# A change to a kernel

A Trainium2 kernel in raw Bass. Each change is traced through the code before it is run; then its result is given, and at the end why.

## The inputs

From the reference program:

~~~python
kernel_name = 'mk_xattn_seq_d1_seqx_r2_e184a8'
~~~

The reference program's inputs, by name, type and shape:

~~~text
x: float32 [2, 2048, 640]
ctx_2048: float32 [2, 154, 1024]
L0_xattn_Wq: float32 [640, 640]
L0_xattn_Wk: float32 [640, 1024]
L0_xattn_Wv: float32 [640, 1024]
L0_xattn_Wk_ip: float32 [640, 1024]
L0_xattn_Wv_ip: float32 [640, 1024]
L0_xattn_Wo: float32 [640, 640]
L0_xattn_bo: float32 [640]
~~~

## The kernel

This version passes the check below.

~~~python
from contextlib import ExitStack
import numpy as np
import concourse.bass as bass
from concourse import mybir
ACT = mybir.ActivationFunctionType
ALU = mybir.AluOpType
AXIS = mybir.AxisListType
F32 = mybir.dt.float32
F32R = mybir.dt.float32r
P = 128
BATCHES, SEQ, C, CTX_C = 2, 2048, 640, 1024
HEADS, KEYS, BRANCHES = 20, 77, 2
D = C // HEADS
SCALE = float(np.float32(1.0) / np.sqrt(np.float32(D)))
GROUP = P // D
GROUPS = C // P
CTX_CHUNKS = CTX_C // P
N = 256
SUB = N // P
TILES = BATCHES * SEQ // N
STEPS = TILES // BATCHES
UNITS = TILES * GROUPS
BLK = GROUP * KEYS
SHIFT_ROW = 3 * D
STACK = SHIFT_ROW + BRANCHES
MAXES = SUB * BRANCHES
A_ITEMS = MAXES + 1
SPREAD_LAG = 5
OUT_LAG = 10
HALF = D // 2
PIECES = [(0, 1), (1, 2), (2, 4), (4, 6), (6, 8)]
DMA = 16
class Unit:
    def __init__(self, t, c):
        carry, c = divmod(c, GROUPS * BATCHES)
        self.t, self.c = t + carry, c
        self.batch, self.g = divmod(c, GROUPS)
        self.slot = c % 2
        self.fixed = isinstance(self.t, int)
    def plus(self, k):
        return Unit(self.t, self.c + k)
    def tile_plus(self, k):
        return Unit(self.t, self.c - self.g + k * GROUPS)
    def number(self, scale=1, plus=0):
        return self.t * (GROUPS * BATCHES * scale) + (self.c * scale + plus)
    def tile(self, scale=1, plus=0):
        return self.t * (BATCHES * scale) + (self.batch * scale + plus)
    def uses_of_slot(self, scale=1):
        return self.t * (GROUPS * BATCHES // 2 * scale) + (self.c // 2 + 1) * scale
    def exists(self):
        return not self.fixed or 0 <= self.t < STEPS
def wait(eng, sem, value):
    if not isinstance(value, int) or value > 0:
        eng.wait_ge(sem, value)
def build(nc, x_d, ctx_d, wq_d, wk_d, wv_d, wo_d, bo_d, out_d):
    with ExitStack() as stack:
        def sbuf(name, shape, dt=F32, scope=stack):
            return scope.enter_context(nc.sbuf_tensor(name, shape, dt))
        def psum(name):
            return stack.enter_context(nc.psum_tensor(name, [P, 512], F32))
        def sem(name):
            return stack.enter_context(nc.semaphore(name))
        wq_hi = sbuf("wq_hi", [P, GROUPS, C], F32R)
        wo_hi = sbuf("wo_hi", [P, GROUPS, C], F32R)
        with ExitStack() as raw:
            wq_raw = sbuf("wq_raw", [P, GROUPS, C], scope=raw)
            wo_raw = sbuf("wo_raw", [P, GROUPS, C], scope=raw)
        wq_lo = sbuf("wq_lo", [P, GROUPS, C], F32R)
        wo_lo = sbuf("wo_lo", [P, GROUPS, C], F32R)
        k_stack = sbuf("k_stack", [P, BRANCHES, HEADS, BATCHES, KEYS], F32R)
        k_diag = sbuf("k_diag", [P, BRANCHES, GROUPS, BATCHES, GROUP, KEYS], F32R)
        v = sbuf("v", [P, BRANCHES, BATCHES, C])
        bo = sbuf("bo", [P, GROUPS])
        ident = sbuf("ident", [P, P])
        sum_first = sbuf("sum_first", [P, D])
        sum_one = sbuf("sum_one", [P, 2 * D])
        low_rows = sbuf("low_rows", [P, 1])
        spread = sbuf("spread", [P, BRANCHES * GROUPS, GROUP, D], F32R)
        x_raw = sbuf("x_raw", [P, GROUPS, N])
        x_hi = sbuf("x_hi", [P, BATCHES, GROUPS, N], F32R)
        x_lo = sbuf("x_lo", [P, BATCHES, GROUPS, N], F32R)
        q_hi = sbuf("q_hi", [P, 2, N], F32R)
        q_stack = sbuf("q_stack", [P, 2, GROUP, N], F32R)
        row_max = sbuf("row_max", [P, 2, SUB, BRANCHES * GROUP])
        max_rows = sbuf("max_rows", [BRANCHES * GROUP, 2, N], F32R)
        with ExitStack() as before:
            stage = [sbuf(f"stage{i}", [P, CTX_CHUNKS * C], scope=before) for i in range(BRANCHES)]
            ctx = sbuf("ctx", [P, CTX_CHUNKS, BRANCHES, BATCHES, KEYS], scope=before)
        probs = sbuf("probs", [P, GROUP, BRANCHES * N])
        scaled = sbuf("scaled", [P, 2, BRANCHES * N])
        attn_hi = sbuf("attn_hi", [P, BATCHES, GROUPS, N], F32R)
        pv_sb = sbuf("pv_sb", [P, GROUPS, BRANCHES * N])
        attn_lo = sbuf("attn_lo", [P, BATCHES, GROUPS, N], F32R)
        res = sbuf("res", [P, GROUPS, N])
        inv = sbuf("inv", [P, N])
        inv_hi = sbuf("inv_hi", [P, N], F32R)
        inv_parts = sbuf("inv_parts", [P, N], F32R)
        y = sbuf("y", [P, 2, N])
        v_chan = [stage[0][:, (GROUP + 2) * BRANCHES * N + br * GROUPS * BATCHES * KEYS:][:, 0:GROUPS * BATCHES * KEYS]
                  .rearrange("p (g n) -> p g n", g=GROUPS) for br in range(BRANCHES)]
        q_ps = psum("q_ps")
        x_ps = psum("x_ps")
        a_ps = [psum("a_ps0"), psum("a_ps1")]
        b_ps = [psum("b_ps0"), psum("b_ps1")]
        pv_ps = psum("pv_ps")
        sum_ps = psum("sum_ps")
        x_loaded = sem("x_loaded")
        wq_loaded, wo_loaded = sem("wq_loaded"), sem("wo_loaded")
        bo_loaded = sem("bo_loaded")
        ctx_loaded = [sem(f"ctx_loaded{n}") for n in range(len(PIECES))]
        wk_loaded = [[sem(f"wk_loaded{br}_{n}") for n in range(len(PIECES))] for br in range(BRANCHES)]
        wv_loaded = [[sem(f"wv_loaded{br}_{n}") for n in range(len(PIECES))] for br in range(BRANCHES)]
        wq_hi_done, wq_lo_done = sem("wq_hi_done"), sem("wq_lo_done")
        wo_hi_done, wo_lo_done = sem("wo_hi_done"), sem("wo_lo_done")
        zeroed = sem("zeroed")
        consts = sem("consts")
        low_rows_done = sem("low_rows_done")
        shift_done = sem("shift_done")
        k_acc = sem("k_acc")
        k_hi_done = sem("k_hi_done")
        k_lo_done = sem("k_lo_done")
        k_copied = [sem(f"k_copied{n}") for n in range(2)]
        v_acc = sem("v_acc")
        v_kept = [sem(f"v_kept{n}") for n in range(2)]
        v_turned = sem("v_turned")
        v_done = [sem(f"v_done{n}") for n in range(2)]
        v_zeroed = sem("v_zeroed")
        probs_zeroed = sem("probs_zeroed")
        x_hi_done, x_lo_done = sem("x_hi_done"), sem("x_lo_done")
        q_acc = sem("q_acc")
        q_hi_done = sem("q_hi_done")
        q_top_done = sem("q_top_done")
        q_low_done = sem("q_low_done")
        q_third = [sem(f"q_third{s}") for s in range(2)]
        a_ready, a_drained = sem("a_ready"), sem("a_drained")
        max_in = [sem(f"max_in{s}") for s in range(2)]
        b_ready, b_drained = sem("b_ready"), sem("b_drained")
        pv_ready = sem("pv_ready")
        pv_drained = sem("pv_drained")
        inv_done = sem("inv_done")
        sums_kept = sem("sums_kept")
        inv_spread = sem("inv_spread")
        out_ready = sem("out_ready")
        scaled_done = sem("scaled_done")
        y_done = sem("y_done")
        y_added = sem("y_added")
        last_added = sem("last_added")
        attn_done = sem("attn_done")
        attn_hi_done, attn_lo_done = sem("attn_hi_done"), sem("attn_lo_done")
        res_loaded = [sem(f"res_loaded{m}") for m in range(GROUPS)]
        stored = sem("stored")
        INV_STEPS = 3
        K_ITEMS = BRANCHES * GROUPS
        k_banks = [a_ps, b_ps]
        v_banks = [[pv_ps, sum_ps], b_ps]
        turn_banks = [x_ps, pv_ps, sum_ps]
        def group_cols(g):
            return slice(g // 2 * BATCHES * KEYS, (g // 2 + 1) * BATCHES * KEYS)
        LAST = Unit(STEPS - 1, GROUPS)
        last_spread = [sum_ps, pv_ps]
        last_out = [*a_ps, *b_ps, q_ps]
        LAST_CHUNKS = [LAST.plus(m) for m in range(-GROUPS, GROUPS)]
        def last_place(c):
            return x_raw[:, c.g, :] if c.number() >= LAST.number() else res[:, c.g, :]
        block = stack.enter_context(nc.Block())
        def stages(emit):
            def pair(t):
                for c in range(GROUPS * BATCHES):
                    emit(Unit(t, c))
            pair(0)
            with emit.engine.Fori(1, STEPS - 1) as t:
                pair(t)
            pair(STEPS - 1)
        @block.sync
        def _(sp):
            def pieces(weights, br, loaded, with_ctx=False):
                w = stage[br][:].rearrange("p (k c) -> p k c", k=CTX_CHUNKS)
                for n, (first, end) in enumerate(PIECES):
                    if with_ctx:
                        sp.dma_start(ctx[:, first:end], ctx_d[:, first:end]).then_inc(ctx_loaded[n], DMA)
                    sp.dma_start(w[:, first:end], weights[br, :, first:end]).then_inc(loaded[br][n], DMA)
            pieces(wk_d, 0, wk_loaded, with_ctx=True)
            pieces(wk_d, 1, wk_loaded)
            sp.dma_start(wq_raw[:], wq_d).then_inc(wq_loaded, DMA)
            sp.dma_start(x_raw[:], x_d[0, 0]).then_inc(x_loaded, DMA)
            sp.dma_start(bo[:], bo_d).then_inc(bo_loaded, DMA)
            sp.wait_ge(k_acc, 1)
            pieces(wv_d, 0, wv_loaded)
            sp.wait_ge(k_acc, 2)
            pieces(wv_d, 1, wv_loaded)
            sp.dma_start(wo_raw[:], wo_d).then_inc(wo_loaded, DMA)
            sp.wait_ge(x_lo_done, 1)
            sp.dma_start(x_raw[:], x_d[0, 1]).then_inc(x_loaded, DMA)
            def maxima(u):
                wait(sp, a_drained, u.number(A_ITEMS, A_ITEMS))
                for br in range(BRANCHES):
                    sp.dma_start(q_stack[SHIFT_ROW + br:SHIFT_ROW + br + 1, u.slot].bitcast(F32),
                                 max_rows[br * GROUP:(br + 1) * GROUP, u.slot, :].bitcast(F32)).then_inc(max_in[u.slot], DMA)
            def store(c):
                wait(sp, y_added, c.number(1, 1))
                sp.dma_start(out_d[c.t, c.batch, :, c.g, :], res[:, c.g, :]).then_inc(stored, DMA)
            def load_residual(c):
                wait(sp, stored, c.number(DMA, (1 - GROUPS) * DMA))
                if c.fixed and c.number() == 0:
                    sp.wait_ge(v_acc, BRANCHES)
                sp.dma_start(res[:, c.g, :], x_d[c.t, c.batch, :, c.g, :]).then_inc(res_loaded[c.g], DMA)
            def third_block(u):
                wait(sp, q_top_done, u.number(1, 1))
                sp.dma_start(q_stack[2 * D:3 * D, u.slot].bitcast(F32),
                             q_stack[0:D, u.slot].bitcast(F32)).then_inc(q_third[u.slot], DMA)
            def emit(u):
                ahead = u.tile_plus(2)
                if u.plus(1).exists():
                    maxima(u.plus(1))
                if u.plus(2).exists():
                    third_block(u.plus(2))
                if u.plus(-OUT_LAG).exists():
                    store(u.plus(-OUT_LAG))
                if u.plus(GROUPS - OUT_LAG).exists():
                    load_residual(u.plus(GROUPS - OUT_LAG))
                if u.g == 2 and ahead.exists():
                    wait(sp, x_lo_done, u.tile(1, 2))
                    sp.dma_start(x_raw[:], x_d[ahead.t, ahead.batch]).then_inc(x_loaded, DMA)
            third_block(Unit(0, 0))
            maxima(Unit(0, 0))
            third_block(Unit(0, 1))
            emit.engine = sp
            stages(emit)
            for n, c in enumerate(LAST_CHUNKS):
                sp.wait_ge(last_added, n + 1)
                sp.dma_start(out_d[c.t, c.batch, :, c.g, :], last_place(c)).then_inc(stored, DMA)
            sp.wait_ge(stored, TILES * GROUPS * DMA)
        @block.gpsimd
        def _(pool):
            nc.gpsimd.memset(ident[:], 0.0).then_inc(consts, 1)
            pool.wait_ge(consts, 1)
            nc.gpsimd.affine_select(out=ident[:], in_=ident[:], compare_op=ALU.not_equal, fill=1.0, base=0,
                                    pattern=[[-1, P]], channel_multiplier=1).then_inc(consts, 1)
            nc.gpsimd.memset(sum_one[:], 0.0).then_inc(consts, 1)
            nc.gpsimd.memset(sum_first[:], 1.0).then_inc(consts, 1)
            pool.wait_ge(consts, 4)
            nc.gpsimd.memset(sum_one[:, D - 1:2 * D:HALF], 1.0).then_inc(consts, 1)
            for c in (0, HALF):
                nc.gpsimd.memset(sum_first[:, c + 1:c + BRANCHES * GROUPS], 0.0).then_inc(consts, 1)
            nc.gpsimd.memset(k_diag[:, 1].bitcast(F32), 0.0).then_inc(zeroed, 1)
            nc.gpsimd.memset(spread[:].bitcast(F32), 0.0).then_inc(consts, 1)
            for step, row in enumerate((0, HALF)):
                pool.wait_ge(consts, 8 + step)
                nc.gpsimd.affine_select(out=spread[:], in_=spread[:], compare_op=ALU.not_equal, fill=1.0, base=-row,
                                        pattern=[[-1, BRANCHES * GROUPS], [-D, GROUP], [0, D]],
                                        channel_multiplier=1).then_inc(consts, 1)
            def split_x(u):
                wait(pool, x_hi_done, u.tile(1, 1))
                nc.gpsimd.tensor_tensor(x_lo[:, u.batch], x_raw[:], x_hi[:, u.batch].bitcast(F32),
                                        ALU.subtract).then_inc(x_lo_done, 1)
            def add_branches(u):
                wait(pool, scaled_done, u.number(1, 1))
                s = u.slot
                nc.gpsimd.tensor_tensor(scaled[:, s, 0:N], scaled[:, s, 0:N], scaled[:, s, N:2 * N],
                                        ALU.add).then_inc(attn_done, 1)
            def attn_low(u):
                wait(pool, attn_hi_done, u.number(1, 1))
                nc.gpsimd.tensor_tensor(attn_lo[:, u.batch, u.g, :], scaled[:, u.slot, 0:N], attn_hi[:, u.batch, u.g, :].bitcast(F32),
                                        ALU.subtract).then_inc(attn_lo_done, 1)
            def add_residual(c):
                wait(pool, y_done, c.number(1, 1))
                wait(pool, res_loaded[c.g], c.tile(DMA, DMA))
                nc.gpsimd.tensor_tensor(res[:, c.g, :], y[:, c.slot, :], res[:, c.g, :], ALU.add).then_inc(y_added, 1)
            def emit(u):
                ahead, norm, chunk = u.tile_plus(1), u.plus(-1 - SPREAD_LAG), u.plus(-OUT_LAG)
                if norm.exists():
                    add_branches(norm)
                    attn_low(norm)
                if u.g == 1 and ahead.exists() and not (u.fixed and u.number() == 1):
                    split_x(ahead)
                if chunk.exists():
                    add_residual(chunk)
            split_x(Unit(0, 0))
            split_x(Unit(0, GROUPS))
            emit.engine = pool
            stages(emit)
            add_branches(LAST.plus(-1))
            attn_low(LAST.plus(-1))
            add_branches(LAST)
            for g in range(GROUPS):
                if g + 1 < GROUPS:
                    add_branches(LAST.plus(g + 1))
                attn_low(LAST.plus(g))
        @block.scalar
        def _(act):
            def q_high(u):
                wait(act, q_acc, u.number(1, 1))
                wait(act, a_ready, u.number(A_ITEMS, -A_ITEMS))
                wait(act, q_low_done, u.number(1, -1))
                nc.scalar.activation(q_hi[:, u.slot, :], q_ps[:, 0:N], ACT.Copy).then_inc(q_hi_done, 1)
            def q_top(u, heads):
                wait(act, b_ready, u.number(GROUP, -GROUP))
                wait(act, q_hi_done, u.number(1, 1))
                for j in heads:
                    done = nc.scalar.activation(q_stack[0:D, u.slot, j, :],
                                                q_hi[j * D:(j + 1) * D, u.slot, :].bitcast(F32), ACT.Copy)
                    if j == GROUP - 1:
                        done.then_inc(q_top_done, 1)
            def exp(u, j):
                wait(act, b_ready, u.number(GROUP, j + 1))
                if j == 0:
                    wait(act, pv_ready, u.number())
                nc.scalar.activation(probs[0:KEYS, j, :], b_ps[j % 2][0:KEYS, :], ACT.Exp).then_inc(b_drained, 1)
            def keep_pv(u):
                wait(act, pv_ready, u.number(1, 1))
                wait(act, scaled_done, u.number(1, 1 - SPREAD_LAG))
                nc.scalar.activation(pv_sb[:, u.g, :], pv_ps[:], ACT.Copy).then_inc(pv_drained, 1)
            def split_x(u):
                wait(act, x_loaded, u.tile(DMA, DMA))
                wait(act, q_acc, u.number(1, -GROUPS))
                nc.scalar.activation(x_hi[:, u.batch], x_raw[:], ACT.Copy).then_inc(x_hi_done, 1)
            def keep_sums(u):
                wait(act, pv_ready, u.number(1, GROUPS))
                wait(act, inv_done, u.tile(INV_STEPS))
                nc.scalar.activation(inv[:], sum_ps[:, 0:N], ACT.Copy).then_inc(sums_kept, 1)
            def add_bias(c):
                wait(act, out_ready, c.number(1, 1))
                nc.scalar.activation(y[:, c.slot, :], x_ps[:, 0:N], ACT.Identity, bias=bo[:, c.g:c.g + 1]).then_inc(y_done, 1)
            def attn_high(u):
                wait(act, attn_done, u.number(1, 1))
                nc.scalar.activation(attn_hi[:, u.batch, u.g, :], scaled[:, u.slot, 0:N], ACT.Copy).then_inc(attn_hi_done, 1)
            def emit(u):
                before, ahead, nxt = u.tile_plus(-1), u.tile_plus(2), u.plus(2)
                norm, chunk = u.plus(-1 - SPREAD_LAG), u.plus(-OUT_LAG)
                exp(u, 0)
                exp(u, 1)
                if u.plus(-1).exists():
                    keep_pv(u.plus(-1))
                if u.g == 0 and before.exists():
                    keep_sums(before)
                exp(u, 2)
                if norm.exists():
                    attn_high(norm)
                exp(u, 3)
                if nxt.exists():
                    q_high(nxt)
                    q_top(nxt, range(GROUP))
                if chunk.exists():
                    add_bias(chunk)
                if u.g == GROUPS - 1 and ahead.exists():
                    split_x(ahead)
                if u.fixed and u.number() == 0:
                    split_x(Unit(0, GROUPS))
                if u.fixed and u.number() in range(GROUPS):
                    weight_high(wo_hi[:, u.g], wo_raw[:, u.g], wo_loaded, wo_hi_done)
            def weight_high(hi, raw, loaded, done):
                act.wait_ge(loaded, DMA)
                nc.scalar.activation(hi, raw, ACT.Copy).then_inc(done, 1)
            def keys_high(item):
                br, g = divmod(item, GROUPS)
                act.wait_ge(k_acc, br + 1)
                if g >= 2:
                    act.wait_ge(k_lo_done, item - 1)
                for j in range(GROUP):
                    rows = slice(j * D, (j + 1) * D)
                    done = nc.scalar.activation(
                        k_diag[rows, br, g, :, j, :],
                        k_banks[br][g % 2][rows, group_cols(g)].rearrange("p (b n) -> p b n", b=BATCHES),
                        ACT.Copy, scale=SCALE)
                done.then_inc(k_hi_done, 1)
                act.wait_ge(k_hi_done, item + 1)
                for j in range(GROUP):
                    nc.scalar.activation(k_stack[0:D, br, g * GROUP + j],
                                         k_diag[j * D:(j + 1) * D, br, g, :, j, :].bitcast(F32),
                                         ACT.Copy).then_inc(k_copied[0], 1)
            def keep_v(br):
                act.wait_ge(v_acc, br + 1)
                nc.scalar.activation(v_chan[br][:, 0::2],
                                     v_banks[br][0][:, 0:3 * BATCHES * KEYS].rearrange("p (g n) -> p g n", g=3),
                                     ACT.Copy).then_inc(v_kept[0], 1)
            def place_v(item):
                br, g = divmod(item, GROUPS)
                act.wait_ge(v_turned, item + 1)
                nc.scalar.activation(v[0:KEYS, br, :, g * P:(g + 1) * P],
                                     turn_banks[item % 3][0:KEYS, 0:BATCHES * P].rearrange("p (b c) -> p b c", b=BATCHES),
                                     ACT.Copy).then_inc(v_done[0], 1)
            act.wait_ge(zeroed, 2)
            for item in range(GROUPS):
                keys_high(item)
            weight_high(wq_hi[:], wq_raw[:], wq_loaded, wq_hi_done)
            split_x(Unit(0, 0))
            for item in range(GROUPS, K_ITEMS):
                keys_high(item)
            keep_v(0)
            q_high(Unit(0, 0))
            q_top(Unit(0, 0), range(GROUP))
            act.wait_ge(v_zeroed, 1)
            for item in range(0, GROUPS, 2):
                place_v(item)
            keep_v(1)
            q_high(Unit(0, 1))
            for item in range(GROUPS + 1, K_ITEMS, 2):
                place_v(item)
            q_top(Unit(0, 1), range(GROUP))
            act.wait_ge(probs_zeroed, 1)
            act.wait_ge(bo_loaded, DMA)
            emit.engine = act
            stages(emit)
            keep_pv(LAST.plus(GROUPS - 1))
            keep_sums(LAST)
            for g in range(-1, GROUPS):
                attn_high(LAST.plus(g))
        @block.vector
        def _(dve):
            nc.vector.memset(k_diag[:, 0].bitcast(F32), 0.0).then_inc(zeroed, 1)
            nc.vector.memset(k_stack[SHIFT_ROW:STACK].bitcast(F32), 1.0).then_inc(shift_done, 1)
            nc.vector.memset(v[64:P], 0.0).then_inc(v_zeroed, 1)
            dve.wait_ge(consts, 2)
            nc.vector.tensor_reduce(low_rows[:], ident[:].rearrange("p (j d) -> p j d", j=GROUP)[:, :, HALF:], AXIS.XY,
                                    ALU.add, negate=True).then_inc(low_rows_done, 1)
            dve.wait_ge(shift_done, 1)
            for br in range(BRANCHES):
                pick = ident[SHIFT_ROW:STACK, SHIFT_ROW + br:SHIFT_ROW + br + 1]
                nc.vector.tensor_scalar(k_stack[SHIFT_ROW:STACK, br], k_stack[SHIFT_ROW:STACK, br].bitcast(F32),
                                        pick, -1.0, ALU.mult, ALU.mult).then_inc(shift_done, 1)
            def weight_low(hi, raw, lo, hi_done, count, done):
                dve.wait_ge(hi_done, count)
                nc.vector.tensor_tensor(lo, raw, hi.bitcast(F32), ALU.subtract).then_inc(done, 1)
            def q_low(u):
                wait(dve, q_hi_done, u.number(1, 1))
                wait(dve, b_ready, u.number(GROUP, -GROUP))
                for j in range(GROUP):
                    rows = slice(j * D, (j + 1) * D)
                    done = nc.vector.tensor_tensor(q_stack[D:2 * D, u.slot, j, :], q_ps[rows, 0:N],
                                                   q_hi[rows, u.slot, :].bitcast(F32), ALU.subtract)
                done.then_inc(q_low_done, 1)
            def max_piece(u, k):
                item = u.number(A_ITEMS, k)
                sub, br = divmod(k, BRANCHES)
                wait(dve, a_ready, u.number(A_ITEMS, k + 1))
                bank = a_ps[(u.c * A_ITEMS + k) % 2]
                nc.vector.tensor_reduce(row_max[:, u.slot, sub, br * GROUP:(br + 1) * GROUP],
                                        bank[:, 0:BLK].rearrange("p (j n) -> p j n", j=GROUP), AXIS.X,
                                        ALU.max).then_inc(a_drained, 1)
            def max_turned(u):
                wait(dve, a_ready, u.number(A_ITEMS, A_ITEMS))
                wait(dve, max_in[u.slot], u.uses_of_slot(BRANCHES * DMA) - BRANCHES * DMA)
                nc.vector.tensor_copy(max_rows[:, u.slot, :],
                                      a_ps[(u.c * A_ITEMS + MAXES) % 2][0:BRANCHES * GROUP, 0:N]).then_inc(a_drained, 1)
            def invert_sums(u):
                wait(dve, sums_kept, u.tile(1, 1))
                nc.vector.reciprocal(inv[:], inv[:]).then_inc(inv_done, 1)
                wait(dve, inv_spread, u.number())
                wait(dve, inv_done, u.tile(INV_STEPS, 1))
                nc.vector.tensor_copy(inv_hi[:], inv[:]).then_inc(inv_done, 1)
                wait(dve, inv_done, u.tile(INV_STEPS, 2))
                nc.vector.scalar_tensor_tensor(out=inv_parts[:], in0=inv_hi[:].bitcast(F32), scalar=low_rows[:],
                                               in1=inv[:], op0=ALU.mult, op1=ALU.add).then_inc(inv_done, 1)
            def normalise(u, bank=x_ps):
                wait(dve, inv_spread, u.number(1, 1))
                wait(dve, pv_drained, u.number(1, 1))
                wait(dve, attn_lo_done, u.number(1, -1))
                nc.vector.tensor_tensor(scaled[:, u.slot, :], bank[:], pv_sb[:, u.g, :],
                                        ALU.mult).then_inc(scaled_done, 1)
            def finish_last(c):
                bank = last_out[c.g] if c.number() >= LAST.number() else x_ps
                dve.wait_ge(out_ready, c.number(1, 1))
                if bank is x_ps:
                    dve.wait_ge(res_loaded[c.g], c.tile(DMA, DMA))
                nc.vector.scalar_tensor_tensor(out=last_place(c), in0=bank[:, 0:N], scalar=bo[:, c.g:c.g + 1],
                                               in1=last_place(c), op0=ALU.add, op1=ALU.add).then_inc(last_added, 1)
            def emit(u):
                norm, nxt = u.plus(-1 - SPREAD_LAG), u.plus(1)
                if norm.exists():
                    normalise(norm)
                if nxt.exists():
                    for k in range(MAXES):
                        max_piece(nxt, k)
                    max_turned(nxt)
                if u.g == 0 and u.tile_plus(-1).exists():
                    invert_sums(u.tile_plus(-1))
                if u.plus(2).exists():
                    q_low(u.plus(2))
                if u.fixed and u.number() in range(GROUPS):
                    weight_low(wo_hi[:, u.g], wo_raw[:, u.g], wo_lo[:, u.g], wo_hi_done, u.g + 1, wo_lo_done)
            def keys_low(item):
                br, g = divmod(item, GROUPS)
                dve.wait_ge(k_hi_done, item + 1)
                for j in range(GROUP):
                    rows = slice(j * D, (j + 1) * D)
                    done = nc.vector.scalar_tensor_tensor(
                        out=k_stack[2 * D:3 * D, br, g * GROUP + j],
                        in0=k_banks[br][g % 2][rows, group_cols(g)].rearrange("p (b n) -> p b n", b=BATCHES),
                        scalar=SCALE, in1=k_diag[rows, br, g, :, j, :].bitcast(F32), op0=ALU.mult, op1=ALU.subtract)
                done.then_inc(k_lo_done, 1)
                for j in range(GROUP):
                    nc.vector.tensor_copy(k_stack[D:2 * D, br, g * GROUP + j],
                                          k_diag[j * D:(j + 1) * D, br, g, :, j, :].bitcast(F32)).then_inc(k_copied[1], 1)
            def keep_v(br):
                dve.wait_ge(v_acc, br + 1)
                nc.vector.tensor_copy(v_chan[br][:, 1::2],
                                      v_banks[br][1][:, 0:2 * BATCHES * KEYS].rearrange("p (g n) -> p g n", g=2)
                                      ).then_inc(v_kept[1], 1)
            def place_v(item):
                br, g = divmod(item, GROUPS)
                dve.wait_ge(v_turned, item + 1)
                nc.vector.tensor_copy(v[0:KEYS, br, :, g * P:(g + 1) * P],
                                      turn_banks[item % 3][0:KEYS, 0:BATCHES * P].rearrange("p (b c) -> p b c", b=BATCHES)
                                      ).then_inc(v_done[1], 1)
            for item in range(GROUPS):
                keys_low(item)
            weight_low(wq_hi[:], wq_raw[:], wq_lo[:], wq_hi_done, 1, wq_lo_done)
            for item in range(GROUPS, K_ITEMS):
                keys_low(item)
            keep_v(0)
            q_low(Unit(0, 0))
            nc.vector.memset(probs[64:P], 0.0).then_inc(probs_zeroed, 1)
            for k in range(MAXES):
                max_piece(Unit(0, 0), k)
            dve.wait_ge(v_zeroed, 1)
            max_turned(Unit(0, 0))
            for item in range(1, GROUPS, 2):
                place_v(item)
            keep_v(1)
            for item in range(GROUPS, K_ITEMS, 2):
                place_v(item)
            q_low(Unit(0, 1))
            dve.wait_ge(bo_loaded, DMA)
            dve.wait_ge(low_rows_done, 1)
            emit.engine = dve
            stages(emit)
            normalise(LAST.plus(-1))
            invert_sums(LAST)
            for g in range(GROUPS):
                finish_last(LAST_CHUNKS[g])
                normalise(LAST.plus(g), last_spread[g % 2])
            for c in LAST_CHUNKS[GROUPS:]:
                finish_last(c)
        @block.tensor
        def _(pe):
            PASSES = 3
            def three_pass(out, hi, lo, moving_hi, moving_lo):
                passes = [(hi, moving_hi), (lo, moving_hi), (hi, moving_lo)]
                steps = [(*p, k) for p in passes for k in range(GROUPS - 1)] + [(*p, GROUPS - 1) for p in passes]
                for n, (w, m, k) in enumerate(steps):
                    yield lambda w=w, m=m, k=k, n=n: nc.tensor.matmul(
                        out, w(k), m(k), start=(n == 0), stop=(n == len(steps) - 1), skip_group_check=True)
            def project_q(u):
                cols = slice(u.g * P, (u.g + 1) * P)
                steps = list(three_pass(q_ps[:, 0:N], lambda k: wq_hi[:, k, cols], lambda k: wq_lo[:, k, cols],
                                        lambda k: x_hi[:, u.batch, k, :], lambda k: x_lo[:, u.batch, k, :]))
                def first():
                    if u.g == 0:
                        wait(pe, x_lo_done, u.tile(1, 1))
                    wait(pe, q_low_done, u.number())
                    steps[0]()
                return [first, *steps[1:-1], lambda: steps[-1]().then_inc(q_acc, 1)]
            def max_scores(u, k):
                sub, br = divmod(k, BRANCHES)
                if k == 0:
                    wait(pe, q_hi_done, u.number(1, 1))
                wait(pe, a_drained, u.number(A_ITEMS, k - 1))
                nc.tensor.matmul(a_ps[(u.c * A_ITEMS + k) % 2][:, 0:BLK], q_hi[:, u.slot, sub * P:(sub + 1) * P],
                                 k_diag[:, br, u.g, u.batch].rearrange("p j n -> p (j n)"),
                                 start=True, stop=True).then_inc(a_ready, 1)
            def turn_maxima(u):
                wait(pe, a_drained, u.number(A_ITEMS, MAXES))
                for sub in range(SUB):
                    done = nc.tensor.transpose(
                        a_ps[(u.c * A_ITEMS + MAXES) % 2][0:BRANCHES * GROUP, sub * P:(sub + 1) * P],
                        row_max[:, u.slot, sub, :], ident[:])
                done.then_inc(a_ready, 1)
            def scores(u, j):
                if j == 0:
                    wait(pe, q_low_done, u.number(1, 1))
                    wait(pe, q_third[u.slot], u.uses_of_slot(DMA))
                    wait(pe, max_in[u.slot], u.uses_of_slot(BRANCHES * DMA))
                wait(pe, b_drained, u.number(GROUP, j - 1))
                for br in range(BRANCHES):
                    done = nc.tensor.matmul(b_ps[j % 2][0:KEYS, br * N:(br + 1) * N],
                                            k_stack[0:STACK, br, u.g * GROUP + j, u.batch, :],
                                            q_stack[0:STACK, u.slot, j, :], start=True, stop=True)
                done.then_inc(b_ready, 1)
            def row_sums(u):
                wait(pe, b_drained, u.number(GROUP, GROUP))
                if u.g == 0:
                    wait(pe, sums_kept, u.tile())
                for br in range(BRANCHES):
                    c = BRANCHES * u.g + br
                    first = c == 0
                    for j in range(GROUP):
                        nc.tensor.matmul(sum_ps[j * D:(j + 1) * D, 0:N],
                                         sum_first[:] if first else sum_one[:, D - 1 - c:2 * D - 1 - c],
                                         probs[:, j, br * N:(br + 1) * N], start=first,
                                         stop=(c == BRANCHES * GROUPS - 1), skip_group_check=True)
            def weigh_values(u):
                wait(pe, pv_drained, u.number())
                for br in range(BRANCHES):
                    for j in range(GROUP):
                        h = u.g * GROUP + j
                        done = nc.tensor.matmul(pv_ps[j * D:(j + 1) * D, br * N:(br + 1) * N],
                                                v[:, br, u.batch, h * D:(h + 1) * D],
                                                probs[:, j, br * N:(br + 1) * N], start=True, stop=True)
                done.then_inc(pv_ready, 1)
            def spread_matmuls(u, bank):
                for br in range(BRANCHES):
                    sel = spread[:, BRANCHES * u.g + br].rearrange("p j d -> p (j d)")
                    done = nc.tensor.matmul(bank[:, br * N:(br + 1) * N], sel, inv_parts[:], start=True, stop=True)
                done.then_inc(inv_spread, 1)
            def spread_inverse(u):
                if u.g == 0:
                    wait(pe, inv_done, u.tile(INV_STEPS, INV_STEPS))
                wait(pe, scaled_done, u.number())
                wait(pe, y_done, u.number(1, 1 + SPREAD_LAG - OUT_LAG))
                spread_matmuls(u, x_ps)
            def project_out(c):
                cols = slice(c.g * P, (c.g + 1) * P)
                steps = list(three_pass(x_ps[:, 0:N], lambda k: wo_hi[:, k, cols], lambda k: wo_lo[:, k, cols],
                                        lambda k: attn_hi[:, c.batch, k, :], lambda k: attn_lo[:, c.batch, k, :]))
                needs = {0: (attn_hi_done, GROUPS - 1), 2 * (GROUPS - 1): (attn_lo_done, GROUPS - 1),
                         PASSES * (GROUPS - 1): (attn_hi_done, GROUPS), PASSES * GROUPS - 1: (attn_lo_done, GROUPS)}
                def run(n):
                    if n == 0:
                        wait(pe, scaled_done, c.number(1, OUT_LAG - SPREAD_LAG))
                        if c.fixed and c.number() > LAST_CHUNKS[0].number():
                            pe.wait_ge(last_added, c.number() - LAST_CHUNKS[0].number())
                    if c.g == 0 and n in needs:
                        part, count = needs[n]
                        wait(pe, part, c.number(1, count))
                    done = steps[n]()
                    if n == len(steps) - 1:
                        done.then_inc(out_ready, 1)
                return [lambda n=n: run(n) for n in range(len(steps))]
            def end_last_tiles():
                def spread_last(g):
                    if g == 0:
                        pe.wait_ge(inv_done, LAST.tile(INV_STEPS, INV_STEPS))
                    elif g == 1:
                        pe.wait_ge(pv_drained, UNITS)
                    else:
                        pe.wait_ge(scaled_done, LAST.number(1, g - 1))
                    spread_matmuls(LAST.plus(g), last_spread[g % 2])
                def grow(k):
                    chunks = [(last_out[m][:, 0:N], slice(m * P, (m + 1) * P)) for m in range(GROUPS)]
                    pe.wait_ge(attn_hi_done, LAST.number(1, k + 1))
                    for out, cols in chunks:
                        for w in (wo_hi, wo_lo):
                            nc.tensor.matmul(out, w[:, k, cols], attn_hi[:, LAST.batch, k, :],
                                             start=(k == 0 and w is wo_hi), stop=False, skip_group_check=True)
                    pe.wait_ge(attn_lo_done, LAST.number(1, k + 1))
                    for out, cols in chunks:
                        done = nc.tensor.matmul(out, wo_hi[:, k, cols], attn_lo[:, LAST.batch, k, :], start=False,
                                                stop=(k == GROUPS - 1), skip_group_check=True)
                        if k == GROUPS - 1:
                            done.then_inc(out_ready, 1)
                for g in range(GROUPS):
                    run(project_out(LAST_CHUNKS[g]))
                    spread_last(g)
                    if g >= 2:
                        grow(g - 2)
                grow(GROUPS - 2)
                grow(GROUPS - 1)
            def run(steps):
                for step in steps:
                    step()
            def emit(u):
                nxt, norm, chunk = u.plus(1), u.plus(-SPREAD_LAG), u.plus(-OUT_LAG)
                q = project_q(u.plus(2)) if u.plus(2).exists() else []
                def find_max(k):
                    if nxt.exists():
                        max_scores(nxt, k) if k < MAXES else turn_maxima(nxt)
                find_max(0)
                find_max(1)
                scores(u, 0)
                scores(u, 1)
                run(q[:5])
                find_max(2)
                scores(u, 2)
                find_max(3)
                run(q[5:7])
                scores(u, 3)
                run(q[7:10])
                find_max(MAXES)
                run(q[10:])
                if chunk.exists():
                    run(project_out(chunk))
                row_sums(u)
                if norm.exists() and norm.g > 0:
                    spread_inverse(norm)
                weigh_values(u)
                if norm.exists() and norm.g == 0:
                    spread_inverse(norm)
                if u.fixed and u.number() == OUT_LAG - 1:
                    pe.wait_ge(wo_lo_done, GROUPS)
            def project_ctx(banks, weights_loaded, br, chunks, done_sem):
                w = stage[br][:].rearrange("p (k c) -> p k c", k=CTX_CHUNKS)
                for k in chunks:
                    for n, (first, _) in enumerate(PIECES):
                        if k == first:
                            pe.wait_ge(ctx_loaded[n], DMA)
                            pe.wait_ge(weights_loaded[br][n], DMA)
                    for g in range(GROUPS):
                        done = nc.tensor.matmul(banks[g % 2][:, group_cols(g)], w[:, k, g * P:(g + 1) * P],
                                                ctx[:, k, br].rearrange("p b n -> p (b n)"), start=(k == 0 and g < 2),
                                                stop=(k == CTX_CHUNKS - 1), skip_group_check=True)
                    if k == CTX_CHUNKS - 1:
                        done.then_inc(done_sem, 1)
            def turn_v(item):
                br, g = divmod(item, GROUPS)
                pe.wait_ge(v_kept[g % 2], br + 1)
                if item >= 3:
                    pe.wait_ge(v_done[(item - 3) % 2], (item - 3) // 2 + 1)
                for b in range(BATCHES):
                    done = nc.tensor.transpose(turn_banks[item % 3][0:KEYS, b * P:(b + 1) * P],
                                               v_chan[br][:, g, b * KEYS:(b + 1) * KEYS], ident[:])
                done.then_inc(v_turned, 1)
            for br in range(BRANCHES):
                project_ctx(k_banks[br], wk_loaded, br, range(CTX_CHUNKS), k_acc)
            project_ctx(v_banks[0], wv_loaded, 0, range(CTX_CHUNKS), v_acc)
            pe.wait_ge(wq_lo_done, 1)
            for step in project_q(Unit(0, 0)):
                step()
            pe.wait_ge(k_lo_done, K_ITEMS)
            pe.wait_ge(consts, 10)
            first = Unit(0, 0)
            for chunks, between in (
                    (range(0, 4), [lambda: max_scores(first, 0), lambda: max_scores(first, 1)]),
                    (range(4, 5), [lambda: max_scores(first, 2), lambda: max_scores(first, 3)]),
                    (range(5, 6), [lambda: turn_maxima(first), lambda: turn_v(0), lambda: turn_v(1)]),
                    (range(6, 7), [lambda: turn_v(2), lambda: turn_v(3), lambda: turn_v(4)]),
                    (range(7, 8), project_q(Unit(0, 1)))):
                project_ctx(v_banks[1], wv_loaded, 1, chunks, v_acc)
                for step in between:
                    step()
            for item in range(GROUPS, K_ITEMS):
                turn_v(item)
            for n in range(2):
                pe.wait_ge(v_done[n], K_ITEMS // 2)
                pe.wait_ge(k_copied[n], K_ITEMS * GROUP)
            pe.wait_ge(shift_done, 1 + BRANCHES)
            emit.engine = pe
            stages(emit)
            end_last_tiles()
def kernel(x, ctx_2048, L0_xattn_Wq, L0_xattn_Wk, L0_xattn_Wv, L0_xattn_Wk_ip, L0_xattn_Wv_ip, L0_xattn_Wo, L0_xattn_bo):
    import concourse.bacc as bacc
    from concourse.bass_utils import run_bass_kernel_spmd
    def chunked(w):
        w = np.asarray(w)
        return np.ascontiguousarray(w.T.reshape(w.shape[1] // P, P, w.shape[0]).transpose(1, 0, 2))
    x = np.asarray(x)
    ctx = np.asarray(ctx_2048)
    arrays = {
        "x_in": np.ascontiguousarray(x.reshape(BATCHES, STEPS, N, GROUPS, P).transpose(1, 0, 4, 3, 2)),
        "ctx_in": np.ascontiguousarray(ctx.reshape(BATCHES, BRANCHES, KEYS, CTX_CHUNKS, P).transpose(4, 3, 1, 0, 2)),
        "wq_in": chunked(L0_xattn_Wq),
        "wk_in": np.stack([chunked(L0_xattn_Wk), chunked(L0_xattn_Wk_ip)]),
        "wv_in": np.stack([chunked(L0_xattn_Wv), chunked(L0_xattn_Wv_ip)]),
        "wo_in": chunked(L0_xattn_Wo),
        "bo_in": np.ascontiguousarray(np.asarray(L0_xattn_bo).reshape(GROUPS, P).T),
    }
    nc = bacc.Bacc("TRN2", target_bir_lowering=False, num_devices=1)
    args = [nc.dram_tensor(name, a.shape, mybir.dt.from_np(a.dtype), kind="ExternalInput").ap()
            for name, a in arrays.items()]
    out = nc.dram_tensor("y_out", (STEPS, BATCHES, P, GROUPS, N), F32, kind="ExternalOutput").ap()
    build(nc, *args, out)
    y = run_bass_kernel_spmd(nc, [arrays], core_ids=[0]).results[0]["y_out"]
    return np.ascontiguousarray(y.transpose(1, 0, 4, 3, 2)).reshape(BATCHES, SEQ, C)
~~~

## The check

Each version is built for the chip and then run in the instruction-level simulator with its race detector on. The run must end, and the outputs must be finite and agree with the reference within bounds. A version can fail by a data race, a semaphore race, a deadlock, NaN or inf, wrong values, a read of memory that it has not written, or a refusal by the build. The simulator fills memory that was never written with NaN and refuses most reads of bytes that still belong to an earlier tile.

## Change 1, to the kernel above

~~~diff
--- before.py
+++ after.py
@@ -81,8 +81,8 @@
         x_lo = sbuf("x_lo", [P, BATCHES, GROUPS, N], F32R)
         q_hi = sbuf("q_hi", [P, 2, N], F32R)
         q_stack = sbuf("q_stack", [P, 2, GROUP, N], F32R)
-        row_max = sbuf("row_max", [P, 2, SUB, BRANCHES * GROUP])
-        max_rows = sbuf("max_rows", [BRANCHES * GROUP, 2, N], F32R)
+        row_max = sbuf("row_max", [P, 2, BRANCHES, GROUP, SUB])
+        max_rows = sbuf("max_rows", [BRANCHES * SUB * GROUP, 2, P], F32R)
         with ExitStack() as before:
             stage = [sbuf(f"stage{i}", [P, CTX_CHUNKS * C], scope=before) for i in range(BRANCHES)]
             ctx = sbuf("ctx", [P, CTX_CHUNKS, BRANCHES, BATCHES, KEYS], scope=before)
@@ -157,8 +157,7 @@
         def group_cols(g):
             return slice(g // 2 * BATCHES * KEYS, (g // 2 + 1) * BATCHES * KEYS)
         LAST = Unit(STEPS - 1, GROUPS)
-        last_spread = [sum_ps, pv_ps]
-        last_out = [*a_ps, *b_ps, q_ps]
+        last_out = [x_ps, pv_ps, x_ps, pv_ps, x_ps, *a_ps, *b_ps, q_ps]
         LAST_CHUNKS = [LAST.plus(m) for m in range(-GROUPS, GROUPS)]
         def last_place(c):
             return x_raw[:, c.g, :] if c.number() >= LAST.number() else res[:, c.g, :]
@@ -195,7 +194,8 @@
                 wait(sp, a_drained, u.number(A_ITEMS, A_ITEMS))
                 for br in range(BRANCHES):
                     sp.dma_start(q_stack[SHIFT_ROW + br:SHIFT_ROW + br + 1, u.slot].bitcast(F32),
-                                 max_rows[br * GROUP:(br + 1) * GROUP, u.slot, :].bitcast(F32)).then_inc(max_in[u.slot], DMA)
+                                 max_rows[br * SUB * GROUP:(br + 1) * SUB * GROUP, u.slot, :].bitcast(F32)
+                                 ).then_inc(max_in[u.slot], DMA)
             def store(c):
                 wait(sp, y_added, c.number(1, 1))
                 sp.dma_start(out_d[c.t, c.batch, :, c.g, :], res[:, c.g, :]).then_inc(stored, DMA)
@@ -434,14 +434,14 @@
                 sub, br = divmod(k, BRANCHES)
                 wait(dve, a_ready, u.number(A_ITEMS, k + 1))
                 bank = a_ps[(u.c * A_ITEMS + k) % 2]
-                nc.vector.tensor_reduce(row_max[:, u.slot, sub, br * GROUP:(br + 1) * GROUP],
+                nc.vector.tensor_reduce(row_max[:, u.slot, br, :, sub],
                                         bank[:, 0:BLK].rearrange("p (j n) -> p j n", j=GROUP), AXIS.X,
                                         ALU.max).then_inc(a_drained, 1)
             def max_turned(u):
                 wait(dve, a_ready, u.number(A_ITEMS, A_ITEMS))
                 wait(dve, max_in[u.slot], u.uses_of_slot(BRANCHES * DMA) - BRANCHES * DMA)
                 nc.vector.tensor_copy(max_rows[:, u.slot, :],
-                                      a_ps[(u.c * A_ITEMS + MAXES) % 2][0:BRANCHES * GROUP, 0:N]).then_inc(a_drained, 1)
+                                      a_ps[(u.c * A_ITEMS + MAXES) % 2][0:BRANCHES * SUB * GROUP, 0:P]).then_inc(a_drained, 1)
             def invert_sums(u):
                 wait(dve, sums_kept, u.tile(1, 1))
                 nc.vector.reciprocal(inv[:], inv[:]).then_inc(inv_done, 1)
@@ -457,12 +457,12 @@
                 wait(dve, attn_lo_done, u.number(1, -1))
                 nc.vector.tensor_tensor(scaled[:, u.slot, :], bank[:], pv_sb[:, u.g, :],
                                         ALU.mult).then_inc(scaled_done, 1)
-            def finish_last(c):
-                bank = last_out[c.g] if c.number() >= LAST.number() else x_ps
+            def finish_last(n):
+                c = LAST_CHUNKS[n]
                 dve.wait_ge(out_ready, c.number(1, 1))
-                if bank is x_ps:
+                if c.number() < LAST.number():
                     dve.wait_ge(res_loaded[c.g], c.tile(DMA, DMA))
-                nc.vector.scalar_tensor_tensor(out=last_place(c), in0=bank[:, 0:N], scalar=bo[:, c.g:c.g + 1],
+                nc.vector.scalar_tensor_tensor(out=last_place(c), in0=last_out[n][:, 0:N], scalar=bo[:, c.g:c.g + 1],
                                                in1=last_place(c), op0=ALU.add, op1=ALU.add).then_inc(last_added, 1)
             def emit(u):
                 norm, nxt = u.plus(-1 - SPREAD_LAG), u.plus(1)
@@ -526,11 +526,15 @@
             stages(emit)
             normalise(LAST.plus(-1))
             invert_sums(LAST)
-            for g in range(GROUPS):
-                finish_last(LAST_CHUNKS[g])
-                normalise(LAST.plus(g), last_spread[g % 2])
-            for c in LAST_CHUNKS[GROUPS:]:
-                finish_last(c)
+            finish_last(0)
+            normalise(LAST, sum_ps)
+            finish_last(1)
+            for g in (1, 2, 3):
+                normalise(LAST.plus(g), sum_ps)
+                finish_last(g + 1)
+            normalise(LAST.plus(4), sum_ps)
+            for n in range(GROUPS, 2 * GROUPS):
+                finish_last(n)
         @block.tensor
         def _(pe):
             PASSES = 3
@@ -560,11 +564,8 @@
                                  start=True, stop=True).then_inc(a_ready, 1)
             def turn_maxima(u):
                 wait(pe, a_drained, u.number(A_ITEMS, MAXES))
-                for sub in range(SUB):
-                    done = nc.tensor.transpose(
-                        a_ps[(u.c * A_ITEMS + MAXES) % 2][0:BRANCHES * GROUP, sub * P:(sub + 1) * P],
-                        row_max[:, u.slot, sub, :], ident[:])
-                done.then_inc(a_ready, 1)
+                nc.tensor.transpose(a_ps[(u.c * A_ITEMS + MAXES) % 2][0:BRANCHES * SUB * GROUP, 0:P],
+                                    row_max[:, u.slot].rearrange("p r j s -> p (r j s)"), ident[:]).then_inc(a_ready, 1)
             def scores(u, j):
                 if j == 0:
                     wait(pe, q_low_done, u.number(1, 1))
@@ -608,17 +609,19 @@
                 wait(pe, scaled_done, u.number())
                 wait(pe, y_done, u.number(1, 1 + SPREAD_LAG - OUT_LAG))
                 spread_matmuls(u, x_ps)
-            def project_out(c):
+            def project_out(c, bank=x_ps):
                 cols = slice(c.g * P, (c.g + 1) * P)
-                steps = list(three_pass(x_ps[:, 0:N], lambda k: wo_hi[:, k, cols], lambda k: wo_lo[:, k, cols],
+                steps = list(three_pass(bank[:, 0:N], lambda k: wo_hi[:, k, cols], lambda k: wo_lo[:, k, cols],
                                         lambda k: attn_hi[:, c.batch, k, :], lambda k: attn_lo[:, c.batch, k, :]))
                 needs = {0: (attn_hi_done, GROUPS - 1), 2 * (GROUPS - 1): (attn_lo_done, GROUPS - 1),
                          PASSES * (GROUPS - 1): (attn_hi_done, GROUPS), PASSES * GROUPS - 1: (attn_lo_done, GROUPS)}
                 def run(n):
-                    if n == 0:
+                    if n == 0 and not (c.fixed and c.number() > LAST_CHUNKS[0].number()):
                         wait(pe, scaled_done, c.number(1, OUT_LAG - SPREAD_LAG))
-                        if c.fixed and c.number() > LAST_CHUNKS[0].number():
-                            pe.wait_ge(last_added, c.number() - LAST_CHUNKS[0].number())
+                    elif n == 0 and c.g == 1:
+                        pe.wait_ge(pv_drained, UNITS)
+                    elif n == 0:
+                        pe.wait_ge(last_added, c.g - 1)
                     if c.g == 0 and n in needs:
                         part, count = needs[n]
                         wait(pe, part, c.number(1, count))
@@ -630,14 +633,12 @@
                 def spread_last(g):
                     if g == 0:
                         pe.wait_ge(inv_done, LAST.tile(INV_STEPS, INV_STEPS))
-                    elif g == 1:
-                        pe.wait_ge(pv_drained, UNITS)
                     else:
-                        pe.wait_ge(scaled_done, LAST.number(1, g - 1))
-                    spread_matmuls(LAST.plus(g), last_spread[g % 2])
+                        pe.wait_ge(scaled_done, LAST.number(1, g))
+                    spread_matmuls(LAST.plus(g), sum_ps)
                 def grow(k):
-                    chunks = [(last_out[m][:, 0:N], slice(m * P, (m + 1) * P)) for m in range(GROUPS)]
                     pe.wait_ge(attn_hi_done, LAST.number(1, k + 1))
+                    chunks = [(bank[:, 0:N], slice(m * P, (m + 1) * P)) for m, bank in enumerate(last_out[GROUPS:])]
                     for out, cols in chunks:
                         for w in (wo_hi, wo_lo):
                             nc.tensor.matmul(out, w[:, k, cols], attn_hi[:, LAST.batch, k, :],
@@ -648,13 +649,23 @@
                                                 stop=(k == GROUPS - 1), skip_group_check=True)
                         if k == GROUPS - 1:
                             done.then_inc(out_ready, 1)
-                for g in range(GROUPS):
-                    run(project_out(LAST_CHUNKS[g]))
-                    spread_last(g)
-                    if g >= 2:
-                        grow(g - 2)
-                grow(GROUPS - 2)
-                grow(GROUPS - 1)
+                def chunk(n):
+                    run(project_out(LAST_CHUNKS[n], last_out[n]))
+                chunk(0)
+                chunk(1)
+                spread_last(0)
+                chunk(2)
+                spread_last(1)
+                grow(0)
+                chunk(3)
+                spread_last(2)
+                grow(1)
+                spread_last(3)
+                chunk(4)
+                grow(2)
+                spread_last(4)
+                grow(3)
+                grow(4)
             def run(steps):
                 for step in steps:
                     step()
~~~

### Trace

1. The hunks, in order.
 - `row_max` becomes [P,2,BRANCHES,GROUP,SUB]. `max_rows` becomes [16,2,128].
 - `last_spread` goes. `last_out` becomes ten banks: x, pv, x, pv, x, a0, a1, b0, b1, q.
 - `maxima` reads 8 partitions of 128 per branch.
 - `max_piece` writes a strided slice. `max_turned` copies [16,128].
 - `finish_last(n)` indexes `last_out[n]`.
 - The DVE tail is rewritten, with every normalise of the last tile reading `sum_ps`.
 - `turn_maxima` is one transpose.
 - `project_out` takes a bank and has new waits on `pv_drained` and `last_added`.
 - `spread_last` and `grow` change, and the PE tail has a new order.

2. Space and aliases. `row_max` stays at 16*2*4 = 128 bytes per partition. `max_rows` falls from 2048 to 1024 bytes. Everything allocated later moves down by 1024 bytes, which keeps alignment. `v_chan` begins 3072 elements into `stage[0]`, and `probs` plus `scaled` hold 2048+1024 = 3072, so that overlay keeps its relation.

3. Maxima layout. Piece k has `sub, br = divmod(k, 2)`. k=0 writes [br0, j, sub0], k=1 [br1, j, sub0], k=2 [br0, j, sub1], k=3 [br1, j, sub1]. All 16 values per slot are written. Flattened as (r j s), the column is r*8+j*2+s. `transpose` gives PSUM rows in that order with 128 query columns, for [16,128] from [128,16]. `max_turned` copies exactly those, so no unwritten PSUM is read.

4. Does the DMA land each value at its head and query? Source partitions br*8..br*8+7 read in order as j*256+s*128+p. The destination `q_stack[SHIFT_ROW+br, slot]` is [1,4,256], addressed as j*256+n, and `sub*P` selects n = s*128+p in `max_scores`. The orders agree, and both sides hold 1024 elements. Might differing shapes be refused? The former pair was [1,4,256] against [4,256], also unequal in rank; the new pair is [1,4,256] against [8,128]. The destination row is contiguous and can be divided in eight. The Trainium skill does not say what the builder compares. This remains a small risk. The source takes its partitions from dim 0, as the Trainium skill's SBUF page requires.

5. Synchronisation of the maxima. The transpose waits `a_drained` >= `number(5,4)`, so all four reductions have completed. It raises `a_ready` once, as its predecessor did, so A_ITEMS=5 per unit still holds. A rewrite of `row_max` for unit u+2 waits on `a_ready` from later PE matmuls, and matmuls complete in program order according to the Trainium skill's tensor page. `max_rows` reuse waits `max_in[slot]`, 32 per use, still two DMAs of 16.

6. Conditions in `project_out`. STEPS=8, UNITS=80, LAST.number=75 and the first last chunk is 70. In the loop `c.fixed` is false, so the first branch applies with the old `scaled_done` wait. In the last pair, chunks are 60..69, not above 70, so that branch applies again. Chunk 70 waits `scaled_done` >= 75, meaning normalise(74) has read `x_ps`. The bias read of chunk 69 was closed by `y_done` >= 70 in spread_inverse(74).

7. Chunk 71 in `pv_ps`: it waits `pv_drained` >= 80, so ACT's keep_pv(79) has finished. Can ACT get there? keep_pv(79) waits `pv_ready` 80, issued before the tail, and `scaled_done` >= 75, given by the first tail normalise. That normalise needs `attn_lo_done` >= 73, and attn_low(73) belongs to the final pair. No dependency returns to chunk 71.

8. spread 0 in `sum_ps`: it waits `inv_done` >= 48. keep_sums(LAST) waits `pv_ready` 80 and `inv_done` 45, then DVE adds three. So the ACT read of `sum_ps` precedes these matmuls. invert_sums waits `inv_spread` >= 75, reached in the last emit, before any tail spread.

9. Run both queues. PE: chunk0 (`out_ready` 71), chunk1 (72), spread0 (`inv_spread` 76), chunk2 waiting `last_added` 1. DVE: finish0 needs 71 and gives 1; normalise75 needs `inv_spread` 76 and gives `scaled_done` 76; finish1 needs 72 and gives 2. PE spread1 waits `LAST.number(1,1)` = 76, so the reader of `sum_ps` is complete before the overwrite.

10. Middle. DVE normalise76 needs 77 from spread1 and gives `scaled_done` 77; finish2 needs `out_ready` 73 from chunk2. PE grow(0) needs `attn_hi_done` and `attn_lo_done` 76. ACT attn_high(75) and Pool attn_low(75) follow `scaled_done` 76, with Pool add_branches(76) in front, which needs 77. normalise76 relies on spread1, already issued before grow(0), on `pv_drained` >= 77, covered by chunk 71's wait for 80, and on `attn_lo_done` >= 75, from unit 74. It moves on.

11. chunk3 waits `last_added` 2, so `pv_ps` is free. spread2 waits 77. DVE normalise77 needs `attn_lo_done` 76 and gives 78; finish3 uses `out_ready` 74. grow(1) needs the low part of 76, with Pool add_branches(77) before it, satisfied by 78. spread3 waits 78. chunk4 waits `last_added` 3 from finish2, freeing `x_ps`. DVE normalise78 gives 79, then finish4 needs `out_ready` 75.

12. End. grow(2) needs 78; Pool add_branches(78) gets 79 from normalise78, whose spread3 precedes grow(2). spread4 waits 79. normalise79 comes after finish4, whose chunk4 is already issued, and gives 80. grow(3) and grow(4) need 79 and 80. Only grow(4) raises `out_ready`, to 76..80, and finish5..9 follow that order. No cycle appears.

13. Are the grow banks free? a_ps: scores(79) waited `max_in`, which follows `a_drained`. b_ps: row_sums(79) waited `b_drained` 320. q_ps: `q_hi_done` and `q_low_done` for 79 were awaited. Each bank gets one `start` at k=0 with `wo_hi`, and x, pv and sum work is in other banks, so no zero region crosses.

14. PSUM collisions. DVE reads of x, pv and sum are each closed by `last_added` or `scaled_done` before PE rewrites. Each DVE instruction has one PSUM input. `scaled` slot reuse waits `attn_lo_done` two units back. Residual waits remain for n<5, and n>=5 reads `x_raw` as before. SP stores wait `last_added` n+1, in the finish order.

15. Forecast: a pass. The riskiest new access is the repeated spread into `sum_ps`, closed by `pe.wait_ge(scaled_done, LAST.number(1, g))`. The residual doubt is the DMA shape pair of step 4.

Verdict before the run: it passes the check (chance of passing: 88 in 100).

### Result

The version passed the check.

## Why change 1 passed

A near version deadlocked:

~~~text
DeadlockException: Deadlock detected!
simulate(): machine quiescent with 20 timeline(s) still parked — deadlock:
  core 0 I-1902: parked on SemWait { wait: SyncWait { sync_type: semaphore, id: 174, ant_name: Some("attn_done"), wait_mode: sem_ge_imm, wait_value: Some(76), wait_reg: None }, receive_overhead_ns: 8 }
  core 0 I-2908: parked on SemWait { wait: SyncWait { sync_type: semaphore, id: 168, ant_name: Some("inv_spread"), wait_mode: sem_ge_imm, wait_value: Some(76), wait_reg: None }, receive_overhead_ns: 11 }
[cut]
~~~

From that version to this one:

~~~diff
--- before.py
+++ after.py
@@ -617,10 +617,10 @@
                          PASSES * (GROUPS - 1): (attn_hi_done, GROUPS), PASSES * GROUPS - 1: (attn_lo_done, GROUPS)}
                 def run(n):
-                    if n == 0:
+                    if n == 0 and not (c.fixed and c.number() > LAST_CHUNKS[0].number()):
                         wait(pe, scaled_done, c.number(1, OUT_LAG - SPREAD_LAG))
-                        if bank is not x_ps:
-                            pe.wait_ge(pv_drained, UNITS)
-                        if c.fixed and c.number() >= LAST_CHUNKS[2].number():
-                            pe.wait_ge(last_added, c.g - 1)
+                    elif n == 0 and c.g == 1:
+                        pe.wait_ge(pv_drained, UNITS)
+                    elif n == 0:
+                        pe.wait_ge(last_added, c.g - 1)
                     if c.g == 0 and n in needs:
                         part, count = needs[n]
~~~

The tail's easiest break is PE's first wait for chunk 71, because the new order issues `chunk(1)` before `spread_last(0)`. In the near version every chunk ran `wait(pe, scaled_done, c.number(1, OUT_LAG - SPREAD_LAG))`, which for chunk 71 is 71+5 = 76. Count 76 comes from `normalise(LAST, sum_ps)`. That waits `inv_spread` >= 76, which `spread_last(0)` gives, and it stands behind chunk 71 on PE. The message shows a wait on `inv_spread` 76 (by its value DVE's `normalise(LAST, sum_ps)`) and one on `attn_done` 76, likely ACT's `attn_high(LAST)`. The PE wait is in the cut part, so naming it is likely, not shown.

Here `if n == 0 and not (c.fixed and c.number() > LAST_CHUNKS[0].number())` keeps that wait off chunks 71 to 74. Chunk 71 waits only `pv_drained` 80; later ones wait `last_added` 1, 2 and 3, which names the last reader of their bank.

The original also waited 76 at its chunk 71, but issued `spread_last(0)` before it. The rule comes from the code: a queue must not wait on a count that needs an instruction behind it on the same queue.

The trace in hindsight. The forecast was right. Steps 6, 7 and 9 decided it: chunks above 70 skip the `scaled_done` wait, chunk 71 depends on nothing behind it, and spread0 is reached before `scaled_done` 76 is needed.

Step 7 has one false pairing: "needs `attn_lo_done` >= 73, and attn_low(73)". Count 73 is reached by attn_low(72); attn_low(73) gives 74. Both are issued in the final pair, so the conclusion stands. The other counts recompute: 48, 45, 320, `scaled_done` 76 to 80 and `out_ready` 71 to 80.

The doubt of step 4 about the [8,128] source against the [1,4,256] destination is settled for the build and simulator; a chip run is not run.

To carry over. When a kernel's tail is reordered on one queue, recompute each inherited wait's value for each moved item, and check that its producer chain needs nothing issued later on that same queue.
